# A change to a kernel

A Trainium2 kernel in raw Bass. Each change is traced through the code before it is run; then its result is given, and at the end why.

## The inputs

From the reference program:

~~~python
kernel_name = 'mk_adj_preln_d4_adj_64_9318b7'
~~~

The reference program's inputs, by name, type and shape:

~~~text
x: float32 [4096, 64]
adj: float32 [4096, 4096]
L0_gnn_t: float32 [1]
L1_gnn_W: float32 [2, 128, 64]
L2_gnn_weight: float32 [64, 64]
L2_gnn_bias: float32 [64]
L3_gnn_t: float32 [1]
L3_gnn_B: float32 [64, 64]
L3_gnn_W1: float32 [65, 256]
L3_gnn_b1: float32 [256]
L3_gnn_W2: float32 [256, 64]
L3_gnn_b2: float32 [64]
~~~

## The kernel

This version passes the check below. Parts that the changes do not touch are left out, as marked.

~~~python
from contextlib import ExitStack
import numpy as np
import concourse.bass as bass
from concourse import mybir
ALU = mybir.AluOpType
ACT = mybir.ActivationFunctionType
AX_X = mybir.AxisListType.X
F32 = mybir.dt.float32
F16 = mybir.dt.float16
BF16 = mybir.dt.bfloat16
U16 = mybir.dt.uint16
P = 128
N = 4096
D = 64
NT = N // P
W = 512
NC = N // W
TQ = 4
NQ = NT // TQ
BLK = TQ * W
EPS = 1e-5
PRO_GROUPS = 4
L0, L1A, L1B, L2, L3 = range(5)
SPLIT_SWEEPS = (L0, L1A, L1B, L3)
CACHED = (0, 4)
RINGED = (1, 2, 3, 5, 6, 7)
NR = len(RINGED)
SCALE = 4096.0
UNSCALE = 1.0 / (SCALE * SCALE)
NEIGH = 100
BIT = 128.0
L2_UNSCALE = 2.0 ** (127 - NEIGH) / SCALE
XW = 2 * D + 2
COLS = {}
_at = 0
for _name, _n in (("wagg0", D), ("wx0", D), ("wagg1", D), ("wx1", D), ("l2w", D), ("bT", D), ("w1", 256),
                  ("w2", 2 * D), ("w1t", 2), ("b1", 2), ("t", 1), ("bias", D), ("b2", D),
                  ("ident", P), ("joinA", D + 1), ("joinB", D + 1)):
    COLS[_name] = (_at, _at + _n)
    _at += _n
NCOLS = _at
LN_STEPS = 5
EPI_LINKS = {L0: 4 + LN_STEPS, L1A: 0, L1B: LN_STEPS, L2: LN_STEPS, L3: LN_STEPS + 5}
def loaded(p):
    if p == L0:
        return list(range(NQ))
    return list(reversed(RINGED)) if p == L2 else list(RINGED)
def slot_use(p, s, q):
    first = q < 4 if p != L2 else q >= 4
    return 2 * s + (0 if first else 1)
def split_no(p, c, q):
    if p == L0:
        return NQ * c + q
    before = {L1A: 0, L1B: 1, L3: 2}[p]
    return NQ * NC + NR * NC * before + NR * c + RINGED.index(q)
def ring_no(p, c, q):
    return NR * (NC * SPLIT_SWEEPS.index(p) + c) + RINGED.index(q)
def nat_no(p, c, i=0):
    return {L0: c, L1A: 8 + c, L1B: 16 + 2 * c + i, L2: 32 + 2 * c + i, L3: 48 + 2 * c + i}[p]
def tr_no(p, c, i=0):
    return {L1A: c, L1B: 8 + 2 * c + i, L2: 24 + c, L3: 32 + 3 * c + i}[p]
def row_no(p, c):
    return {L0: c, L1B: 8 + c, L2: 16 + c, L3: 24 + c}[p]
def ready_no(p, c):
    return {L0: 0, L2: NC}[p] + c
def h_no(p, c):
    return {L0: 0, L1B: NC, L2: 2 * NC, L3: 3 * NC}[p] + c
def x_no(p, c):
    return NC * p + c
def norm_no(p, c):
    return PRO_GROUPS + {L0: 0, L1B: NC, L2: 2 * NC, L3: 3 * NC}[p] + c
def link_base(p, c):
    return PROLOGUE_LINKS + sum(NC * EPI_LINKS[k] for k in range(p)) + EPI_LINKS[p] * c
PROLOGUE_LINKS = PRO_GROUPS * (LN_STEPS + 2)
HT_ACT = {L0: None, L1A: None, L1B: 6, L2: 6, L3: 5}
HT_PE = {L0: None, L1A: None, L1B: 5, L2: 5, L3: 4}
def sweep_steps(eng, step, finish):
    for p in range(5):
        step(p, 0, 0, (p - 1, NC - 1, 1) if p else None)
        start = 1
        if p == L0:
            step(p, 1, 1, (p, 0, 0))
            step(p, 2, 0, (p, 1, 1))
            start = 3
        with eng.Fori(start, NC - 1, 2) as c:
            step(p, c, 1, (p, c - 1, 0))
            step(p, c + 1, 0, (p, c, 1))
        step(p, NC - 1, 1, (p, NC - 2, 0))
    finish((L3, NC - 1, 1))
def gnn_kernel(nc, x_in, adj_in, wts_in, tri_in, out):
    x1_d = nc.dram_tensor("x1_rows", (P, NT * D), F32, kind="Internal").ap()
    x2_d = nc.dram_tensor("x2_rows", (P, NT * D), F32, kind="Internal").ap()
    x3_d = nc.dram_tensor("x3_rows", (P, NT * D), F32, kind="Internal").ap()
    rows_from = {L0: x_in, L1B: x1_d, L2: x2_d, L3: x3_d}
    rows_to = {L0: x1_d, L1B: x2_d, L2: x3_d, L3: out}
    with ExitStack() as ctx:
        def sb(name, shape, dt):
            return ctx.enter_context(nc.sbuf_tensor(name, shape, dt))
        def psum(name, shape, dt):
            return ctx.enter_context(nc.psum_tensor(name, shape, dt))
        def sem(name):
            return ctx.enter_context(nc.semaphore(name))
        cache = sb("cache", [P, NC * 2 * 2 * BLK], F16)
        ring = sb("ring", [P, 2, 2 * BLK], F16)
        land = sb("land", [P, 4, BLK], F32)
        X = [sb(f"X{i}", [P, NT * XW], F16) for i in range(2)]
        wts = sb("wts", [P, NCOLS], F32)
        ident16 = sb("ident16", [P, P], F16)
        ones16 = sb("ones16", [P, D + 2], F16)
        triA = sb("triA", [P, P], BF16)
        triB = sb("triB", [P, P], BF16)
        accS = sb("accS", [P, W], F32)
        accBS = sb("accBS", [P, W], F32)
        natS = sb("natS", [P, 4 * (D + 1)], F32)
        xin = sb("xin", [P, 4 * D], F32)
        zS = sb("zS", [P, 4 * D], F32)
        tS = sb("tS", [P, 4 * D], F32)
        hS = sb("hS", [P, 4 * D], F32)
        rowsum = sb("rowsum", [P, NT], F32)
        st = sb("st", [P, 16], F32)
        var = sb("var", [P, 8], F32)
        rstd = sb("rstd", [P, 8], F32)
        power = sb("power", [P, 8], F32)
        scale = sb("scale", [P, 1], F32)
        hbias = sb("hbias", [P, 2], F32)
        uS = ring[:, 0, :].bitcast(BF16)
        wS = ring[:, 1, :]
        hidS = land[:, 0, :]
        yS = land[:, 0, 2 * W:2 * W + 4 * D]
        x_all = cache[:, 15 * 2 * BLK:16 * 2 * BLK].bitcast(F32)
        pro = cache[:, 14 * 2 * BLK:15 * 2 * BLK].bitcast(F32)
        tri_f = cache[:, 13 * 2 * BLK:14 * 2 * BLK].bitcast(F32)
        accA = psum("accA", [P, 2, W], F32)
        spare = psum("spare", [P, 4, W], F32)
        nat = psum("nat", [P, W], F32)
        tr = psum("tr", [P, W], F32)
        landed = [sem(f"landed{i}") for i in range(4)]
        wts_in_s, tri_in_s, x_in_s = sem("wts_in"), sem("tri_in"), sem("x_in")
        hi_ready = sem("hi_ready")
        split_ready = sem("split_ready")
        ring_done = sem("ring_done")
        acc_evac, accb_evac = sem("acc_evac"), sem("accb_evac")
        nat_done, nat_evac, nat_used = sem("nat_done"), sem("nat_evac"), sem("nat_used")
        tr_done, tr_evac = sem("tr_done"), sem("tr_evac")
        h_ready = sem("h_ready")
        x_ready = sem("x_ready")
# ... lines 147 to 153 left out
        u_ready = sem("u_ready")
        tri_done = sem("tri_done")
        w_ready = sem("w_ready")
        w_used = sem("w_used")
        def wt(name, rows=P, lo=0, hi=None):
            a, b = COLS[name]
            return wts[0:rows, a + lo:(b if hi is None else a + hi)]
        def chunk_tiles(x, c, lo, n):
            v = x[:, bass.ds(c * (4 * XW), 4 * XW)].rearrange("p (t w) -> p t w", w=XW)
            return v[:, :, lo:lo + n]
        def tile(x, t, lo, n):
            return x[:, t * XW + lo:t * XW + lo + n]
        def cached(c, q, part, k=0, n=TQ):
            return cache[:, bass.ds(c * (4 * BLK) + ((q // 4) * 2 + part) * BLK + k * W, n * W)]
        def ringed(r, part, k=0, n=TQ):
            return ring[:, r % 2, part * BLK + k * W:part * BLK + (k + n) * W]
        def rows4(t):
            return t[:, 0:4 * D].rearrange("p (t d) -> p t d", d=D)
        def spread(col):
            return col.rearrange("p (t o) -> p t o", o=1).to_broadcast([P, col.shape[1], D])
        def over_tiles(name):
            return wt(name).rearrange("p (o d) -> p o d", o=1).to_broadcast([P, 4, D])
        block = ctx.enter_context(nc.Block())
        @block.sync
        def _(sp):
            sp.dma_start(x_all, x_in).then_inc(x_in_s, 16)
            sp.dma_start(wts[:, :], wts_in).then_inc(wts_in_s, 16)
            sp.dma_start(tri_f[:, 0:2 * P], tri_in).then_inc(tri_in_s, 16)
            def step(p, c, par, before):
                qs = loaded(p)
                for i, q in enumerate(qs):
                    if p == L0:
                        if i >= 4:
                            sp.wait_ge(split_ready, split_no(p, c, q - 4) + 1)
                        elif not (isinstance(c, int) and c == 0):
                            sp.wait_ge(split_ready, split_no(p, c - 1, q + 4) + 1)
                    else:
                        if i >= 3:
                            pp, pc, pq = p, c, qs[i - 3]
                        elif isinstance(c, int) and c == 0:
                            pp, pc = p - 1, NC - 1
                            pq = [b for b in loaded(pp) if b % 4 == q % 4][-1]
                        else:
                            pp, pc, pq = p, c - 1, qs[i + 3]
                        if pp == L2:
                            sp.wait_ge(u_ready, NT * pc + NT - TQ * pq)
                        else:
                            sp.wait_ge(split_ready, split_no(pp, pc, pq) + 1)
                    sp.dma_start(land[:, q % 4, :], adj_in[bass.ds(c * (NQ * P) + q * P, P), :])\
                        .then_inc(landed[q % 4], 16)
            sweep_steps(sp, step, lambda before: None)
        @block.gpsimd
        def _(pool):
            def inverse_root(number, ntile):
                pool.wait_ge(var_ready, number + 1)
                nc.gpsimd.tensor_tensor(rstd[:, 0:ntile], var[:, 0:ntile], power[:, 0:ntile], ALU.pow)\
                    .then_inc(rstd_ready, 1)
            def split_rows(p, c):
                nxt = X[(p + 1) % 2]
                hi, lo = chunk_tiles(nxt, c, 2, D), chunk_tiles(nxt, c, 2 + D, D)
                if p == L0:
                    pool.wait_ge(h_ready, h_no(p, c) + 1)
                    v = rows4(hS)
                elif p == L1A:
                    pool.wait_ge(x_ready, PRO_GROUPS + x_no(p, c))
                    pool.wait_ge(nat_evac, nat_no(p, c, 0) + 1)
                    nc.gpsimd.tensor_tensor(yS[:, :], natS[:, 0:4 * D], scale[:, 0:1].to_broadcast([P, 4 * D]), ALU.mult)\
                        .then_inc(nat_used, 1)
                    pool.wait_ge(nat_used, nat_no(p, c, 0) + 1)
                    v = rows4(yS)
                else:
                    pool.wait_ge(nat_evac, nat_no(p, c, 1) + 1)
                    v = rows4(natS)
                nc.gpsimd.tensor_copy(hi, v).then_inc(hi_rows, 1)
                pool.wait_ge(hi_rows, x_no(p, c) + 1)
                nc.gpsimd.tensor_tensor(lo, v, hi, ALU.subtract)\
                    .then_inc(x_ready if p in (L0, L1A) else nat_used, 1)
            def epilogue(e):
                p, c, par = e
                if p != L1A:
                    inverse_root(norm_no(p, c), 4)
                if p != L3:
                    split_rows(p, c)
            def step(p, c, par, before):
                if before:
                    epilogue(before)
            nc.gpsimd.memset(power[:, :], -0.5).then_inc(power_ready, 1)
            nc.gpsimd.memset(scale[:, :], SCALE).then_inc(power_ready, 1)
            pool.wait_ge(power_ready, 2)
            for g in range(PRO_GROUPS):
                inverse_root(g, 8)
            sweep_steps(pool, step, epilogue)
        @block.scalar
        def _(act):
            def xin_read(p, c):
                if p == L0:
                    act.wait_ge(rows_used, c + 1)
                else:
                    act.wait_ge(nat_used, nat_no(p, c, 0) + 1)
            def epilogue(at, e):
                p, c, par = e
                if at == 0 and p in rows_from:
                    if not (isinstance(c, int) and c == 0):
                        xin_read(p, c - 1)
                    elif p != L0:
                        xin_read({L1B: L0, L2: L1B, L3: L2}[p], NC - 1)
                    act.dma_start(xin[:, :], rows_from[p][:, bass.ds(c * (4 * D), 4 * D)]).then_inc(rows_in, 16)
                if at == 1:
                    if p == L2:
                        act.wait_ge(w_used, 16 * (c + 1))
                    else:
                        act.wait_ge(ring_done, ring_no(p, c, NQ - 1) + 1)
                    if not (isinstance(c, int) and c == 0 and p == L0):
                        act.wait_ge(nat_done, nat_no(p, c, 0))
                    nc.scalar.activation(accS[:, :], accA[:, par, :], ACT.Copy,
                                         scale=L2_UNSCALE if p == L2 else UNSCALE).then_inc(acc_evac, 1)
                    if p == L0:
                        nc.scalar.activation(accBS[0:D + 2, :], spare[0:D + 2, par, :], ACT.Copy, scale=UNSCALE)\
                            .then_inc(accb_evac, 1)
                    if p in (L1A, L1B):
                        act.wait_ge(tr_done, tr_no(p, c, 0) + 1)
                        nc.scalar.activation(accBS[:, :], tr[:, 0:W // 2].bitcast(F16), ACT.Copy, scale=1.0 / SCALE)\
                            .then_inc(tr_evac, 1)
                if at == 3:
                    n = nat_no(p, c, 0)
                    act.wait_ge(nat_done, n + 1)
                    if not (isinstance(n, int) and n == 0):
                        act.wait_ge(nat_used, n)
                    width = 4 * (D + 1) if p == L0 else 4 * D
                    nc.scalar.activation(natS[:, 0:width], nat[:, 0:width],
                                         ACT.Tanh if p in (L1A, L1B) else ACT.Copy).then_inc(nat_evac, 1)
                if at == HT_ACT[p]:
                    i = 1 if p == L1B else 0
                    act.wait_ge(tr_done, tr_no(p, c, i) + 1)
                    nc.scalar.activation(accBS[0:D, :], tr[0:D, :], ACT.Copy).then_inc(tr_evac, 1)
                if at == 7 and p in (L1B, L2):
                    n = nat_no(p, c, 1)
                    act.wait_ge(nat_done, n + 1)
                    act.wait_ge(nat_used, n)
                    nc.scalar.activation(natS[:, 0:4 * D], nat[:, 0:4 * D], ACT.Copy, scale=SCALE)\
                        .then_inc(nat_evac, 1)
                if p == L3 and at in (6, 7):
                    h = at - 6
                    act.wait_ge(tr_done, tr_no(p, c, 1 + h) + 1)
                    nc.scalar.activation(hidS[:, h * W:(h + 1) * W], tr[:, :], ACT.Tanh, bias=hbias[:, h:h + 1])\
                        .then_inc(tr_evac, 1)
                if p == L3 and at == 7:
                    n = nat_no(p, c, 1)
                    act.wait_ge(nat_done, n + 1)
                    act.wait_ge(nat_used, n)
                    nc.scalar.activation(natS[:, 0:4 * D], nat[:, 0:4 * D], ACT.Copy).then_inc(nat_evac, 1)
                if at == 7 and p in rows_to:
                    if p == L1B:
                        act.wait_ge(nat_used, nat_no(p, c, 0) + 1)
                    elif p == L3:
                        act.wait_ge(nat_used, nat_no(p, c, 1) + 1)
                    else:
                        act.wait_ge(rows_ready, ready_no(p, c) + 1)
                    act.dma_start(rows_to[p][:, bass.ds(c * (4 * D), 4 * D)], zS[:, :]).then_inc(rows_out, 16)
            def main(p, c, par, b):
                if p == L2:
                    for pair in (2 * b, 2 * b + 1):
                        act.wait_ge(tri_done, 16 * c + pair + 1)
                        if pair >= 4 or not (isinstance(c, int) and c == 0):
                            act.wait_ge(w_used, 16 * c + pair - 3)
                        k = pair % 2
                        nc.scalar.activation(wS[:, (pair % 4) * 2 * W:(pair % 4 + 1) * 2 * W].bitcast(U16),
                                             spare[:, 2 * k:2 * k + 2, :].rearrange("p a b -> p (a b)"), ACT.Relu)\
                            .then_inc(w_ready, 1)
                    return
                q = b
                if q not in loaded(p):
                    return
                s = NC * p + c
                act.wait_ge(landed[q % 4], (slot_use(p, s, q) + 1) * 16)
                if p == L0 and q in CACHED:
                    hi = cached(c, q, 0)
                else:
                    n = ring_no(p, c, q)
                    if not (isinstance(n, int) and n < 2):
                        act.wait_ge(ring_done, n - 1)
                    if p == L3 and isinstance(c, int) and c == 0 and q == RINGED[1]:
                        act.wait_ge(w_used, 16 * NC)
                    hi = ringed(RINGED.index(q), 0)
                nc.scalar.activation(hi, land[:, q % 4, :], ACT.Copy, scale=SCALE).then_inc(hi_ready, 1)
            def step(p, c, par, before):
                early = p == L2 and isinstance(c, int) and c == 0
                if early:
                    for b in range(NQ):
                        epilogue(b, before)
                for b in range(NQ):
                    main(p, c, par, b)
                    if before and not early:
                        epilogue(b, before)
            def finish(before):
                for b in range(NQ):
                    epilogue(b, before)
                act.wait_ge(rows_out, 16 * 4 * NC)
            act.wait_ge(const_ready, 1)
            sweep_steps(act, step, finish)
        @block.vector
        def _(dve):
            class Links:
                def __init__(self, base):
                    self.base, self.n = base, 0
                def wait(self):
                    dve.wait_ge(link, self.base + self.n)
                def __call__(self, ins):
                    ins.then_inc(link, 1)
                    self.n += 1
                    self.wait()
            def centre(L, z, t, s0, ntile):
                zv, tv, qv = (a.rearrange("p (t d) -> p t d", d=D) for a in (z, t, s0))
                L(nc.vector.tensor_reduce(st[:, 0:ntile], zv, AX_X, ALU.add))
                L(nc.vector.scalar_tensor_tensor(out=tv, in0=spread(st[:, 0:ntile]), scalar=-1.0 / D, in1=zv,
                                                 op0=ALU.mult, op1=ALU.add))
                L(nc.vector.tensor_tensor(qv, tv, tv, ALU.mult))
            def variance(L, s0, ntile):
                L(nc.vector.tensor_reduce(st[:, 8:8 + ntile], s0.rearrange("p (t d) -> p t d", d=D), AX_X, ALU.add))
                nc.vector.tensor_scalar(var[:, 0:ntile], st[:, 8:8 + ntile], D * EPS, None, ALU.add)\
                    .then_inc(var_ready, 1)
            def norm_relu(L, t, h, ntile, number, scale):
                tv = t.rearrange("p (t d) -> p t d", d=D)
                dve.wait_ge(rstd_ready, number + 1)
                L(nc.vector.tensor_tensor(tv, tv, spread(rstd[:, 0:ntile]), ALU.mult))
                return nc.vector.tensor_scalar(h, t, 0.0, scale * float(np.sqrt(D)), ALU.max, ALU.mult)
            links = {}
            def epilogue(at, e):
# ... lines 382 to 384 left out
                L = links[0]
# ... lines 386 to 389 left out
                def sums_in():
                    dve.wait_ge(nat_evac, n0 + 1)
                def rows_in_sbuf():
                    dve.wait_ge(rows_in, (k + 1) * 16)
                def rows_written():
                    if not (isinstance(k, int) and k == 0):
                        dve.wait_ge(rows_out, k * 16)
                if p == L0:
                    n5 = natS[:, 0:4 * (D + 1)].rearrange("p (t d) -> p t d", d=D + 1)
                    here = X[L0 % 2]
                    if at == 3:
                        sums_in()
                        if not (isinstance(c, int) and c == 0):
                            dve.wait_ge(x_ready, PRO_GROUPS + c)
                        L(nc.vector.tensor_tensor(rows4(hS), chunk_tiles(here, c, 2, D),
                                                  chunk_tiles(here, c, 2 + D, D), ALU.add))
# ... lines 406 to 418 left out
                    if at == 5:
                        dve.wait_ge(rows_ready, ready_no(p, c) + 1)
                        centre(L, zS[:, :], tS[:, :], hS[:, :], 4)
                    if at == 6:
                        variance(L, hS[:, :], 4)
                    if at == 7:
                        norm_relu(L, tS[:, :], hS[:, :], 4, norm_no(p, c), SCALE).then_inc(h_ready, 1)
                elif p in (L1B, L2):
                    if at == 3:
# ... lines 428 to 430 left out
                        new = zS if p == L1B else tS
                        nc.vector.tensor_tensor(new[:, :], xin[:, :], natS[:, 0:4 * D], ALU.add).then_inc(nat_used, 1)
                        dve.wait_ge(nat_used, n0 + 1)
                        if p == L2:
                            nc.vector.tensor_tensor(rows4(zS), rows4(tS), over_tiles("bias"), ALU.add)\
                                .then_inc(rows_ready, 1)
                            dve.wait_ge(rows_ready, ready_no(p, c) + 1)
                        centre(L, zS[:, :], tS[:, :], hS[:, :], 4)
                    if at == 4:
# ... lines 440 to 442 left out
                else:
                    if at == 1:
                        rows_in_sbuf()
                        dve.wait_ge(tr_evac, tr_no(p, c, 0))
                        centre(L, xin[:, :], tS[:, :], hS[:, :], 4)
                    if at == 2:
# ... lines 449 to 451 left out
                    if at == 4:
# ... lines 453 to 458 left out
                        sums_in()
                        nc.vector.tensor_tensor(tS[:, :], xin[:, :], natS[:, 0:4 * D], ALU.add).then_inc(nat_used, 1)
                        dve.wait_ge(nat_used, n0 + 1)
                        L(nc.vector.tensor_tensor(tS[:, :], tS[:, :], yS[:, :], ALU.add))
                        L(nc.vector.tensor_tensor(rows4(yS), rows4(tS), over_tiles("b2"), ALU.add))
                    if at == 7:
                        rows_written()
                        dve.wait_ge(nat_evac, nat_no(p, c, 1) + 1)
                        nc.vector.tensor_tensor(zS[:, :], yS[:, :], natS[:, 0:4 * D], ALU.add).then_inc(nat_used, 1)
            def main(p, c, par, b):
                if p == L2:
                    q = NQ - 1 - b
                    if q not in CACHED:
                        dve.wait_ge(landed[q % 4], (slot_use(p, NC * p + c, q) + 1) * 16)
                    for i in range(TQ):
                        k = TQ - 1 - i
                        t = TQ * b + i
                        src = cached(c, q, 0, k, 1) if q in CACHED else land[:, q % 4, k * W:(k + 1) * W]
                        u = uS[:, (t % 8) * W:(t % 8 + 1) * W]
                        if t >= 8 or not (isinstance(c, int) and c == 0):
                            dve.wait_ge(tri_done, 16 * c + (t - 7) // 2 + 1)
                        if t == 0:
                            nc.vector.tensor_scalar(u, src, 0.0, None, ALU.not_equal).then_inc(u_ready, 1)
                        else:
                            dve.wait_ge(u_ready, NT * c + t)
                            prev = uS[:, ((t - 1) % 8) * W:((t - 1) % 8 + 1) * W]
                            nc.vector.scalar_tensor_tensor(out=u, in0=src, scalar=0.0, in1=prev,
                                                           op0=ALU.not_equal, op1=ALU.add).then_inc(u_ready, 1)
                    return
                q = b
                if q not in loaded(p):
                    return
                n = split_no(p, c, q)
                dve.wait_ge(hi_ready, n + 1)
                if p == L0 and q in CACHED:
                    hi, lo = cached(c, q, 0), cached(c, q, 1)
                else:
                    hi, lo = ringed(RINGED.index(q), 0), ringed(RINGED.index(q), 1)
                nc.vector.scalar_tensor_tensor(out=lo, in0=land[:, q % 4, :], scalar=SCALE, in1=hi,
                                               op0=ALU.mult, op1=ALU.subtract).then_inc(split_ready, 1)
            def step(p, c, par, before):
                early = p == L2 and isinstance(c, int) and c == 0
                first = p == L0 and isinstance(c, int) and c == 0
                if early:
                    for b in range(NQ):
                        epilogue(b, before)
                for b in range(NQ):
                    if first and b % 2 == 0:
                        prologue_group(b // 2)
                    main(p, c, par, b)
                    if before and not early:
                        epilogue(b, before)
            def finish(before):
                for b in range(NQ):
                    epilogue(b, before)
            def prologue_group(g):
                L = Links(g * (LN_STEPS + 2))
                n = 8 * D
                z, t, s0 = x_all[:, g * n:(g + 1) * n], pro[:, 0:n], pro[:, n:2 * n]
                centre(L, z, t, s0, 8)
                variance(L, s0, 8)
                L(norm_relu(L, t, s0, 8, g, SCALE))
                v = X[0][:, g * 8 * XW:(g + 1) * 8 * XW].rearrange("p (t w) -> p t w", w=XW)
                sv = s0.rearrange("p (t d) -> p t d", d=D)
                L(nc.vector.tensor_copy(v[:, :, 2:2 + D], sv))
                nc.vector.tensor_tensor(v[:, :, 2 + D:2 + 2 * D], sv, v[:, :, 2:2 + D], ALU.subtract)\
                    .then_inc(x_ready, 1)
            dve.wait_ge(wts_in_s, 16)
            dve.wait_ge(tri_in_s, 16)
            dve.wait_ge(x_in_s, 16)
            nc.vector.tensor_copy(ident16[:, :], wt("ident"))
            nc.vector.tensor_copy(triA[:, :], tri_f[:, 0:P])
# ... lines 531 to 539 left out
        def _(pe):
            def nat_free(n):
                if not (isinstance(n, int) and n == 0):
                    pe.wait_ge(nat_evac, n)
            def tr_free(n):
                if not (isinstance(n, int) and n == 0):
                    pe.wait_ge(tr_evac, n)
            def acc_ordinal(p, c):
                return NC * p + c
            def epilogue(at, e):
                p, c, par = e
                if at == 0 and p in (L1A, L1B):
# ... lines 552 to 558 left out
                if at == 1:
                    n = nat_no(p, c, 0)
                    nat_free(n)
                    pe.wait_ge(acc_evac, acc_ordinal(p, c) + 1)
                    if p == L0:
                        pe.wait_ge(accb_evac, c + 1)
                        for j in range(4):
                            o = nat[:, j * (D + 1):(j + 1) * (D + 1)]
# ... lines 567 to 569 left out
                    elif p in (L1A, L1B):
                        pe.wait_ge(tr_evac, tr_no(p, c, 0) + 1)
                        k = 0 if p == L1A else 1
                        for j in range(4):
# ... lines 574 to 582 left out
                if at == HT_PE[p]:
                    n = tr_no(p, c, 1 if p == L1B else 0)
                    tr_free(n)
                    pe.wait_ge(h_ready, h_no(p, c) + 1)
                    for j in range(4):
                        last = nc.tensor.matmul(tr[0:D, j * P:(j + 1) * P], hS[:, j * D:(j + 1) * D], wt("ident"),
                                                start=True, stop=True)
                    last.then_inc(tr_done, 1)
                if at == 6 and p in (L1B, L2):
                    n = nat_no(p, c, 1)
                    nat_free(n)
                    pe.wait_ge(tr_evac, tr_no(p, c, 1 if p == L1B else 0) + 1)
                    w = wt("l2w" if p == L1B else "bT", D)
                    for j in range(4):
# ... lines 597 to 605 left out
                if at == 7 and p == L3:
                    n = nat_no(p, c, 1)
                    nat_free(n)
                    pe.wait_ge(tr_evac, tr_no(p, c, 2) + 1)
                    for j in range(4):
                        for h in range(2):
                            last = nc.tensor.matmul(nat[:, j * D:(j + 1) * D],
                                                    hidS[:, h * W + j * P:h * W + (j + 1) * P],
                                                    wt("w2", P, h * D, (h + 1) * D), start=(h == 0), stop=(h == 1))
                    last.then_inc(nat_done, 1)
            def main(p, c, par, b, before):
                x = X[p % 2]
                if p == L2:
                    for pair in (2 * b, 2 * b + 1):
                        triangle(c, pair)
                        if pair >= 2:
                            weigh(c, par, pair - 2)
                        elif before[0] == L2:
                            weigh(before[1], before[2], 14 + pair)
                    return
                q = b
                inring = q in RINGED
                if q in loaded(p):
                    pe.wait_ge(split_ready, split_no(p, c, q) + 1)
                if isinstance(c, int) and c == 0:
                    if p == L3:
                        pe.wait_ge(nat_used, nat_no(L2, q, 1) + 1)
                    else:
                        pe.wait_ge(x_ready, q // 2 + 1 if p == L0 else PRO_GROUPS + NC * (p - 1) + q + 1)
                for k in range(TQ):
                    t = TQ * q + k
                    first, end = t == 0, t == NT - 1
                    if inring:
                        hi, lo = (ringed(RINGED.index(q), part, k, 1) for part in range(2))
                    else:
                        hi, lo = (cached(c, q, part, k, 1) for part in range(2))
                    acc = accA[:, par, :]
                    both = tile(x, t, 2, 2 * D)
                    nc.tensor.matmul(acc, both, hi, start=first, stop=end and p == L0)
                    if p == L0:
                        accb = spare[0:D + 2, par, :]
                        nc.tensor.matmul(accb, tile(x, t, 0, D + 2), lo, start=first, stop=False)
                        last = nc.tensor.matmul(accb, ones16[:, :], hi, start=False, stop=end)
                    else:
                        last = nc.tensor.matmul(acc, both, lo, start=False, stop=end)
                if inring:
                    last.then_inc(ring_done, 1)
            def triangle(c, pair):
                pe.wait_ge(u_ready, NT * c + 2 * pair + 2)
                if pair >= 2 or not (isinstance(c, int) and c == 0):
                    pe.wait_ge(w_ready, 16 * c + pair - 1)
                for i in range(2):
                    t = 2 * pair + i
                    o = spare[:, 2 * (pair % 2) + i, :]
                    last = nc.tensor.matmul(o, triA[:, :], uS[:, (t % 8) * W:(t % 8 + 1) * W],
                                            start=True, stop=(t == 0))
                    if t:
                        last = nc.tensor.matmul(o, triB[:, :], uS[:, ((t - 1) % 8) * W:((t - 1) % 8 + 1) * W],
                                                start=False, stop=True)
                last.then_inc(tri_done, 1)
            def weigh(c, par, pair):
                pe.wait_ge(w_ready, 16 * c + pair + 1)
                for i in range(2):
                    t = 2 * pair + i
                    w = wS[:, ((pair % 4) * 2 + i) * W:((pair % 4) * 2 + i + 1) * W].bitcast(BF16)
                    last = nc.tensor.matmul(accA[:, par, :], tile(X[L2 % 2], NT - 1 - t, 2, 2 * D), w,
                                            start=(t == 0), stop=(t == NT - 1))
                last.then_inc(w_used, 1)
            def step(p, c, par, before):
                early = p == L2 and isinstance(c, int) and c == 0
                if early:
                    for b in range(NQ):
                        epilogue(b, before)
                    pe.wait_ge(nat_used, nat_no(L1B, NC - 1, 1) + 1)
                s = NC * p + c
                if not (isinstance(c, int) and c < 2 and p == L0):
                    pe.wait_ge(acc_evac, s - 1)
                    if p == L0:
                        pe.wait_ge(accb_evac, s - 1)
                if p == L3 and isinstance(c, int) and c == 0:
                    for pair in (14, 15):
                        weigh(before[1], before[2], pair)
                for b in range(NQ):
                    main(p, c, par, b, before)
                    if before and not early:
                        epilogue(b, before)
            def finish(before):
                for b in range(NQ):
                    epilogue(b, before)
            pe.wait_ge(const_ready, 1)
            sweep_steps(pe, step, finish)
def kernel(x, adj, L0_gnn_t, L1_gnn_W, L2_gnn_weight, L2_gnn_bias, L3_gnn_t, L3_gnn_B, L3_gnn_W1,
           L3_gnn_b1, L3_gnn_W2, L3_gnn_b2):
    import concourse.bacc as bacc
    from concourse.bass_utils import run_bass_kernel_spmd
    def host(a):
        return np.asarray(a)
    x_rows = np.ascontiguousarray(host(x).reshape(NT, P, D).transpose(1, 0, 2)).reshape(P, NT * D)
    blocks = np.ascontiguousarray(host(adj).reshape(NC, W, NQ, TQ, P).transpose(0, 2, 4, 3, 1))
    blocks = blocks.reshape(NC * NQ * P, BLK)
    wts = np.zeros((P, NCOLS), np.float32)
    def put(name, a):
        lo, hi = COLS[name]
        wts[0:a.shape[0], lo:hi] = a
    for k in range(2):
        for h in range(2):
            lo, hi = COLS[f"wagg{k}"]
            wts[h * D:(h + 1) * D, lo:hi] = host(L1_gnn_W)[k, 0:D]
            lo, hi = COLS[f"wx{k}"]
            wts[h * D:(h + 1) * D, lo:hi] = host(L1_gnn_W)[k, D:2 * D]
    put("l2w", host(L2_gnn_weight))
    put("bT", host(L3_gnn_B).T)
    put("w1", host(L3_gnn_W1)[0:D])
    put("w2", host(L3_gnn_W2).reshape(2, P, D).transpose(1, 0, 2).reshape(P, 2 * D))
    put("w1t", host(L3_gnn_W1)[D].reshape(2, P).T)
    put("b1", host(L3_gnn_b1).reshape(2, P).T)
    put("t", np.broadcast_to(host(L3_gnn_t).reshape(1, 1), (P, 1)))
    put("bias", np.broadcast_to(host(L2_gnn_bias).reshape(1, D), (P, D)))
    put("b2", np.broadcast_to(host(L3_gnn_b2).reshape(1, D), (P, D)))
    put("ident", np.eye(P, dtype=np.float32))
    eye = np.eye(D, dtype=np.float32)
    put("joinA", np.concatenate([np.concatenate([eye, eye], 0), np.zeros((P, 1), np.float32)], 1))
    join_b = np.zeros((P, D + 1), np.float32)
    join_b[2:2 + D, 0:D] = eye
    join_b[0, D] = 1.0
    put("joinB", join_b)
    i, j = np.arange(P)[:, None], np.arange(P)[None, :]
    tri_a = np.where(i > j, -BIT, np.where(i == j, NEIGH * BIT, 0.0)).astype(np.float32)
    tri_b = np.float32(-BIT) - tri_a
    tri = np.concatenate([tri_a, tri_b], 1)
    nc = bacc.Bacc("TRN2", target_bir_lowering=False, num_devices=1)
    arrays = {"x_rows": x_rows, "adj_blocks": blocks, "weights": wts, "triangles": tri}
    args = [nc.dram_tensor(n, a.shape, mybir.dt.from_np(a.dtype), kind="ExternalInput").ap()
            for n, a in arrays.items()]
    out = nc.dram_tensor("out_rows", (P, NT * D), F32, kind="ExternalOutput").ap()
    gnn_kernel(nc, *args, out)
    r = run_bass_kernel_spmd(nc, [arrays], core_ids=[0])
    got = r.results[0]["out_rows"]
    return np.ascontiguousarray(got.reshape(P, NT, D).transpose(1, 0, 2)).reshape(N, D)
~~~

## The check

Each version is built for the chip and then run in the instruction-level simulator with its race detector on. The run must end, and the outputs must be finite and agree with the reference within bounds. A version can fail by a data race, a semaphore race, a deadlock, NaN or inf, wrong values, a read of memory that it has not written, or a refusal by the build. The simulator fills memory that was never written with NaN and refuses most reads of bytes that still belong to an earlier tile. The race detector takes semaphore waits and drains, with what follows from them, as order. Queue order serves between TensorE's matmuls and transposes, except in the row-tile case below; on another engine it does not order a compute instruction's write after an earlier compute instruction's read, whatever the distance. It also counts as data races, when nothing orders them, two engines on one PSUM bank and 32-partition quadrant, reads included; two matmuls from different row tiles of one tiling mode into one bank and quadrant; and two Pool instructions in which different Q7 cores both read or both write the same 16 partitions, the cores being counted from each operand's start partition. A wait on an engine's compute instruction covers its earlier compute instructions. Most reads of SBUF or PSUM bytes last written under another tensor's name are refused, padding included.

## Change 1, to the kernel above

~~~diff
--- before.py
+++ after.py
@@ -15,16 +15,19 @@
 NT = N // P
 W = 512
 NC = N // W
-TQ = 4
+TQ = 2
 NQ = NT // TQ
 BLK = TQ * W
 EPS = 1e-5
 PRO_GROUPS = 4
 L0, L1A, L1B, L2, L3 = range(5)
 SPLIT_SWEEPS = (L0, L1A, L1B, L3)
-CACHED = (0, 4)
-RINGED = (1, 2, 3, 5, 6, 7)
+CACHED = tuple(range(0, NQ, 4))
+RINGED = tuple(q for q in range(NQ) if q % 4)
 NR = len(RINGED)
+LAND = 8
+LANDR = 6
+RING = 4
 SCALE = 4096.0
 UNSCALE = 1.0 / (SCALE * SCALE)
 NEIGH = 100
@@ -46,7 +49,7 @@
         return list(range(NQ))
     return list(reversed(RINGED)) if p == L2 else list(RINGED)
 def slot_use(p, s, q):
-    first = q < 4 if p != L2 else q >= 4
+    first = q < LAND if p != L2 else q >= LAND
     return 2 * s + (0 if first else 1)
 def split_no(p, c, q):
     if p == L0:
@@ -100,9 +103,9 @@
             return ctx.enter_context(nc.psum_tensor(name, shape, dt))
         def sem(name):
             return ctx.enter_context(nc.semaphore(name))
-        cache = sb("cache", [P, NC * 2 * 2 * BLK], F16)
-        ring = sb("ring", [P, 2, 2 * BLK], F16)
-        land = sb("land", [P, 4, BLK], F32)
+        cache = sb("cache", [P, NC * len(CACHED) * 2 * BLK], F16)
+        ring = sb("ring", [P, RING, 2 * BLK], F16)
+        land = sb("land", [P, LAND, BLK], F32)
         X = [sb(f"X{i}", [P, NT * XW], F16) for i in range(2)]
         wts = sb("wts", [P, NCOLS], F32)
         ident16 = sb("ident16", [P, P], F16)
@@ -123,18 +126,18 @@
         power = sb("power", [P, 8], F32)
         scale = sb("scale", [P, 1], F32)
         hbias = sb("hbias", [P, 2], F32)
-        uS = ring[:, 0, :].bitcast(BF16)
-        wS = ring[:, 1, :]
+        uS = ring[:, 0:2, :].rearrange("p a n -> p (a n)").bitcast(BF16)
+        wS = ring[:, 2:4, :].rearrange("p a n -> p (a n)")
         hidS = land[:, 0, :]
-        yS = land[:, 0, 2 * W:2 * W + 4 * D]
-        x_all = cache[:, 15 * 2 * BLK:16 * 2 * BLK].bitcast(F32)
-        pro = cache[:, 14 * 2 * BLK:15 * 2 * BLK].bitcast(F32)
-        tri_f = cache[:, 13 * 2 * BLK:14 * 2 * BLK].bitcast(F32)
+        yS = land[:, 4, 0:4 * D]
+        x_all = cache[:, 15 * NT * P:16 * NT * P].bitcast(F32)
+        pro = cache[:, 14 * NT * P:15 * NT * P].bitcast(F32)
+        tri_f = cache[:, 13 * NT * P:14 * NT * P].bitcast(F32)
         accA = psum("accA", [P, 2, W], F32)
         spare = psum("spare", [P, 4, W], F32)
         nat = psum("nat", [P, W], F32)
         tr = psum("tr", [P, W], F32)
-        landed = [sem(f"landed{i}") for i in range(4)]
+        landed = [sem(f"landed{i}") for i in range(LAND)]
         wts_in_s, tri_in_s, x_in_s = sem("wts_in"), sem("tri_in"), sem("x_in")
         hi_ready = sem("hi_ready")
         split_ready = sem("split_ready")
@@ -164,9 +167,9 @@
         def tile(x, t, lo, n):
             return x[:, t * XW + lo:t * XW + lo + n]
         def cached(c, q, part, k=0, n=TQ):
-            return cache[:, bass.ds(c * (4 * BLK) + ((q // 4) * 2 + part) * BLK + k * W, n * W)]
+            return cache[:, bass.ds(c * (len(CACHED) * 2 * BLK) + ((q // 4) * 2 + part) * BLK + k * W, n * W)]
         def ringed(r, part, k=0, n=TQ):
-            return ring[:, r % 2, part * BLK + k * W:part * BLK + (k + n) * W]
+            return ring[:, r % RING, part * BLK + k * W:part * BLK + (k + n) * W]
         def rows4(t):
             return t[:, 0:4 * D].rearrange("p (t d) -> p t d", d=D)
         def spread(col):
@@ -183,24 +186,24 @@
                 qs = loaded(p)
                 for i, q in enumerate(qs):
                     if p == L0:
-                        if i >= 4:
-                            sp.wait_ge(split_ready, split_no(p, c, q - 4) + 1)
+                        if i >= LAND:
+                            sp.wait_ge(split_ready, split_no(p, c, q - LAND) + 1)
                         elif not (isinstance(c, int) and c == 0):
-                            sp.wait_ge(split_ready, split_no(p, c - 1, q + 4) + 1)
+                            sp.wait_ge(split_ready, split_no(p, c - 1, q + LAND) + 1)
                     else:
-                        if i >= 3:
-                            pp, pc, pq = p, c, qs[i - 3]
+                        if i >= LANDR:
+                            pp, pc, pq = p, c, qs[i - LANDR]
                         elif isinstance(c, int) and c == 0:
                             pp, pc = p - 1, NC - 1
-                            pq = [b for b in loaded(pp) if b % 4 == q % 4][-1]
+                            pq = [b for b in loaded(pp) if b % LAND == q % LAND][-1]
                         else:
-                            pp, pc, pq = p, c - 1, qs[i + 3]
+                            pp, pc, pq = p, c - 1, qs[i + LANDR]
                         if pp == L2:
                             sp.wait_ge(u_ready, NT * pc + NT - TQ * pq)
                         else:
                             sp.wait_ge(split_ready, split_no(pp, pc, pq) + 1)
-                    sp.dma_start(land[:, q % 4, :], adj_in[bass.ds(c * (NQ * P) + q * P, P), :])\
-                        .then_inc(landed[q % 4], 16)
+                    sp.dma_start(land[:, q % LAND, :], adj_in[bass.ds(c * (NQ * P) + q * P, P), :])\
+                        .then_inc(landed[q % LAND], 16)
             sweep_steps(sp, step, lambda before: None)
         @block.gpsimd
         def _(pool):
@@ -312,42 +315,42 @@
                     act.dma_start(rows_to[p][:, bass.ds(c * (4 * D), 4 * D)], zS[:, :]).then_inc(rows_out, 16)
             def main(p, c, par, b):
                 if p == L2:
-                    for pair in (2 * b, 2 * b + 1):
-                        act.wait_ge(tri_done, 16 * c + pair + 1)
-                        if pair >= 4 or not (isinstance(c, int) and c == 0):
-                            act.wait_ge(w_used, 16 * c + pair - 3)
-                        k = pair % 2
-                        nc.scalar.activation(wS[:, (pair % 4) * 2 * W:(pair % 4 + 1) * 2 * W].bitcast(U16),
-                                             spare[:, 2 * k:2 * k + 2, :].rearrange("p a b -> p (a b)"), ACT.Relu)\
-                            .then_inc(w_ready, 1)
+                    pair = b
+                    act.wait_ge(tri_done, 16 * c + pair + 1)
+                    if pair >= 4 or not (isinstance(c, int) and c == 0):
+                        act.wait_ge(w_used, 16 * c + pair - 3)
+                    k = pair % 2
+                    nc.scalar.activation(wS[:, (pair % 4) * 2 * W:(pair % 4 + 1) * 2 * W].bitcast(U16),
+                                         spare[:, 2 * k:2 * k + 2, :].rearrange("p a b -> p (a b)"), ACT.Relu)\
+                        .then_inc(w_ready, 1)
                     return
                 q = b
                 if q not in loaded(p):
                     return
                 s = NC * p + c
-                act.wait_ge(landed[q % 4], (slot_use(p, s, q) + 1) * 16)
+                act.wait_ge(landed[q % LAND], (slot_use(p, s, q) + 1) * 16)
                 if p == L0 and q in CACHED:
                     hi = cached(c, q, 0)
                 else:
                     n = ring_no(p, c, q)
-                    if not (isinstance(n, int) and n < 2):
-                        act.wait_ge(ring_done, n - 1)
-                    if p == L3 and isinstance(c, int) and c == 0 and q == RINGED[1]:
+                    if not (isinstance(n, int) and n < RING):
+                        act.wait_ge(ring_done, n - RING + 1)
+                    if p == L3 and isinstance(c, int) and c == 0 and q == RINGED[2]:
                         act.wait_ge(w_used, 16 * NC)
                     hi = ringed(RINGED.index(q), 0)
-                nc.scalar.activation(hi, land[:, q % 4, :], ACT.Copy, scale=SCALE).then_inc(hi_ready, 1)
+                nc.scalar.activation(hi, land[:, q % LAND, :], ACT.Copy, scale=SCALE).then_inc(hi_ready, 1)
             def step(p, c, par, before):
                 early = p == L2 and isinstance(c, int) and c == 0
                 if early:
-                    for b in range(NQ):
-                        epilogue(b, before)
+                    for at in range(8):
+                        epilogue(at, before)
                 for b in range(NQ):
                     main(p, c, par, b)
-                    if before and not early:
-                        epilogue(b, before)
+                    if b % 2 and before and not early:
+                        epilogue(b // 2, before)
             def finish(before):
-                for b in range(NQ):
-                    epilogue(b, before)
+                for at in range(8):
+                    epilogue(at, before)
                 act.wait_ge(rows_out, 16 * 4 * NC)
             act.wait_ge(const_ready, 1)
             sweep_steps(act, step, finish)
@@ -469,11 +472,11 @@
                 if p == L2:
                     q = NQ - 1 - b
                     if q not in CACHED:
-                        dve.wait_ge(landed[q % 4], (slot_use(p, NC * p + c, q) + 1) * 16)
+                        dve.wait_ge(landed[q % LAND], (slot_use(p, NC * p + c, q) + 1) * 16)
                     for i in range(TQ):
                         k = TQ - 1 - i
                         t = TQ * b + i
-                        src = cached(c, q, 0, k, 1) if q in CACHED else land[:, q % 4, k * W:(k + 1) * W]
+                        src = cached(c, q, 0, k, 1) if q in CACHED else land[:, q % LAND, k * W:(k + 1) * W]
                         u = uS[:, (t % 8) * W:(t % 8 + 1) * W]
                         if t >= 8 or not (isinstance(c, int) and c == 0):
                             dve.wait_ge(tri_done, 16 * c + (t - 7) // 2 + 1)
@@ -494,23 +497,23 @@
                     hi, lo = cached(c, q, 0), cached(c, q, 1)
                 else:
                     hi, lo = ringed(RINGED.index(q), 0), ringed(RINGED.index(q), 1)
-                nc.vector.scalar_tensor_tensor(out=lo, in0=land[:, q % 4, :], scalar=SCALE, in1=hi,
+                nc.vector.scalar_tensor_tensor(out=lo, in0=land[:, q % LAND, :], scalar=SCALE, in1=hi,
                                                op0=ALU.mult, op1=ALU.subtract).then_inc(split_ready, 1)
             def step(p, c, par, before):
                 early = p == L2 and isinstance(c, int) and c == 0
                 first = p == L0 and isinstance(c, int) and c == 0
                 if early:
-                    for b in range(NQ):
-                        epilogue(b, before)
+                    for at in range(8):
+                        epilogue(at, before)
                 for b in range(NQ):
-                    if first and b % 2 == 0:
-                        prologue_group(b // 2)
+                    if first and b % 4 == 0:
+                        prologue_group(b // 4)
                     main(p, c, par, b)
-                    if before and not early:
-                        epilogue(b, before)
+                    if b % 2 and before and not early:
+                        epilogue(b // 2, before)
             def finish(before):
-                for b in range(NQ):
-                    epilogue(b, before)
+                for at in range(8):
+                    epilogue(at, before)
             def prologue_group(g):
                 L = Links(g * (LN_STEPS + 2))
                 n = 8 * D
@@ -616,22 +619,22 @@
             def main(p, c, par, b, before):
                 x = X[p % 2]
                 if p == L2:
-                    for pair in (2 * b, 2 * b + 1):
-                        triangle(c, pair)
-                        if pair >= 2:
-                            weigh(c, par, pair - 2)
-                        elif before[0] == L2:
-                            weigh(before[1], before[2], 14 + pair)
+                    pair = b
+                    triangle(c, pair)
+                    if pair >= 2:
+                        weigh(c, par, pair - 2)
+                    elif before[0] == L2:
+                        weigh(before[1], before[2], 14 + pair)
                     return
                 q = b
                 inring = q in RINGED
                 if q in loaded(p):
                     pe.wait_ge(split_ready, split_no(p, c, q) + 1)
-                if isinstance(c, int) and c == 0:
+                if isinstance(c, int) and c == 0 and q % 2 == 0:
                     if p == L3:
-                        pe.wait_ge(nat_used, nat_no(L2, q, 1) + 1)
+                        pe.wait_ge(nat_used, nat_no(L2, q // 2, 1) + 1)
                     else:
-                        pe.wait_ge(x_ready, q // 2 + 1 if p == L0 else PRO_GROUPS + NC * (p - 1) + q + 1)
+                        pe.wait_ge(x_ready, q // 4 + 1 if p == L0 else PRO_GROUPS + x_no(p - 1, q // 2) + 1)
                 for k in range(TQ):
                     t = TQ * q + k
                     first, end = t == 0, t == NT - 1
@@ -674,8 +677,8 @@
             def step(p, c, par, before):
                 early = p == L2 and isinstance(c, int) and c == 0
                 if early:
-                    for b in range(NQ):
-                        epilogue(b, before)
+                    for at in range(8):
+                        epilogue(at, before)
                     pe.wait_ge(nat_used, nat_no(L1B, NC - 1, 1) + 1)
                 s = NC * p + c
                 if not (isinstance(c, int) and c < 2 and p == L0):
@@ -687,11 +690,11 @@
                         weigh(before[1], before[2], pair)
                 for b in range(NQ):
                     main(p, c, par, b, before)
-                    if before and not early:
-                        epilogue(b, before)
+                    if b % 2 and before and not early:
+                        epilogue(b // 2, before)
             def finish(before):
-                for b in range(NQ):
-                    epilogue(b, before)
+                for at in range(8):
+                    epilogue(at, before)
             pe.wait_ge(const_ready, 1)
             sweep_steps(pe, step, finish)
 def kernel(x, adj, L0_gnn_t, L1_gnn_W, L2_gnn_weight, L2_gnn_bias, L3_gnn_t, L3_gnn_B, L3_gnn_W1,
~~~

### Trace

1. The diff, hunk by hunk.
- Constants: `TQ` 2, so NQ = 16, BLK = 1024; CACHED = (0,4,8,12), RINGED the other twelve, NR = 12; LAND 8, LANDR 6, RING 4.
- `slot_use`: threshold LAND.
- `cache`, `ring`, `land` reshaped; `uS`, `wS`, `yS`, `x_all`, `pro`, `tri_f` re-cut; eight `landed` semaphores.
- `cached`, `ringed`: new strides.
- Sync step: slot q % 8, look-back 8 and 6.
- Scalar main and step: one pair per b, wait `n - RING + 1`, `w_used` wait at RINGED[2], epilogue at odd b.
- Vector: slot q % 8, prologue at b % 4 == 0, epilogue at odd b.
- Tensor: one pair per b, `x_ready`/`nat_used` waits on even q, epilogue at odd b.

2. Space and views. `cache` 8·4·2·1024 = 65536 elements, `ring` 4·2048 = 8192, `land` 8·1024: all equal to the old sizes. NT·P = 4096 = the old 2·BLK, so `x_all`, `pro`, `tri_f` keep their bytes. `uS` is flat 0..4095 and `wS` 4096..8191 of `ring`, both contiguous. `hidS` is 1024 floats, the 2·W it needs. `yS` moves to slot 4. Outside L0 only RINGED blocks are loaded, and their q % 8 lies in {1,2,3,5,6,7}, so slots 0 and 4 are free there. Four more semaphores stay below the 256 on the core, of which some are reserved.

3. Is `yS` in slot 4 ordered after L0's last use? Its first printed write is the Pool multiply of (L1A,0), behind `x_ready` and `nat_evac` ≥ 9. That evacuation follows ScalarE's `ring_done` wait for (L1A,0,15), which follows TensorE's `split_ready` wait there. VectorE's split of (L0,7,12), the last reader of slot 4, is an earlier VectorE instruction, and ScalarE's own read precedes it through `hi_ready`. Ordered.

4. Cache over prologue data. Chunk 6 covers 49152..57343 and chunk 7 covers 57344..65535, as before. `tri_f` (53248) is now written at (6, q=8), `pro` and `x_all` in chunk 7. ScalarE's write there follows `landed`, whose DMA followed a `split_ready` count of chunk 5 or later, long after the prologue groups in chunk 0.

5. Sync waits. L0: q ≥ 8 waits for the split of q−8; q < 8 waits for (c−1, q+8). Same slot both times. Ringed order 1,2,3,5,6,7,9,10,11,13,14,15: qs[i−6] = q−8 and qs[i+6] = q+8, the same slot. L2 reversed 15,14,13,11,10,9,7,...: i=6, q=7 waits on pq=15, `u_ready` ≥ 32c + 32 − 30 = 32c+2, the two tiles t=0,1 of b=0. For i=0, pq=7 of c−1: 32(c−1)+18; q=7 is b=8, t=16,17, count 18. At (L2,0), q=15 waits for the split of (L1B,7,15). At (L3,0), q=1: the last of reversed RINGED with remainder 1 is 1, wait 224+30; q=1 is b=14, t=28,29. All agree. At (L1A,0), q=1 waits for (L0,7,9).

6. `landed` counts. Each ringed slot takes two DMAs per chunk in every sweep, so use 2s or 2s+1 holds. In L2 q ≥ 8 comes first, as `slot_use` says. Slots 0 and 4 are counted only in L0, where s = c. Each DMA waits for the consumer of the previous one in its slot, so only one is in flight per semaphore.

7. Ring reuse. NR = 12 is a multiple of 4, so the slot is n % 4. `ring_done` ≥ n−3 means uses 0..n−4 are finished, and n−4 held the slot. With literal n < 4 the wait is skipped; c is a literal for 0, 1, 2 in L0, so no negative value arises. VectorE's `lo` write follows `hi_ready`, which follows that wait.

8. L1B to L2. VectorE's first eight `u` writes, after the early epilogue of (L1B,7), hit slots 0 and 1, last read by TensorE at n-indices 8 and 9. The epilogue's `nat_evac` wait lies in left-out lines 428 to 430 (partly left out: epilogue). `wS` writes follow ScalarE's early `ring_done` wait for (L1B,7,15).

9. L2 to L3. Uses n = 288.. of L3 chunk 0: q=1 goes to slot 0, q=2 to slot 1, q=3 to slot 2, q=5 to slot 3. `ring_done` ≥ 285 is long met. Is slot 0 or 1 written while `uS` is still read? ScalarE waited `tri_done` ≥ 128 at pair 15 of chunk 7, so all triangles are finished. These followed `u_ready` ≥ 256, which covers VectorE's `prev` reads. Slots 2 and 3 are `wS`: q=3 = RINGED[2] waits `w_used` ≥ 128, and q=5 comes later on the same queue. TensorE issues pairs 14 and 15 before main at (L3,0), needing only `acc_evac` and `w_ready` ≥ 128. No cycle, no gap.

10. L2 inner order. VectorE at b waits `tri_done` ≥ 16c + (t−7)//2 + 1, t = 2b+i as before in t. TensorE runs triangle(b), then weigh(b−2); ScalarE does pair b. The pair sequence is unchanged; epilogue `at` comes after pair 2at+1, where it came before. At at=0/1, `w_used` ≥ 16(c+1) is needed at at=1, after b=3; weighs 14 and 15 of the earlier chunk are issued at b=0,1. Met.

11. TensorE's X waits at c=0. L0: q=0,2 need 1 group (tiles 0..7); q=4 (tiles 8,9) needs 2; q=12 needs 4. Odd q uses tiles of the same group as q−1. VectorE runs group g at b=4g before its split, so no cycle. L1A and L1B: q uses tiles 2q, 2q+1, chunk q//2; the wait 4 + 8(p−1) + q//2 + 1 is the old value per chunk. The last, q=14, needs chunk 7, whose epilogue runs within this very step. When is it finished? In (L1A,0), `h_ready` for (L0,7) comes at VectorE's at=7, issued after main b=15. TensorE's wait stands at q=14.

12. Is that a cycle? VectorE must pass main b=15 before at=7. Its split of q=15 needs `hi_ready`, so ScalarE must copy q=15 (ring index 11, n = 96+11 = 107), which waits `ring_done` ≥ 104: uses up to 103, index 7, q=10. TensorE finishes q=10 and q=13 before q=14. The DMA for q=15 needs the split of q=7. TensorE's epilogues up to at=6 precede q=14; ScalarE's at=6 precedes main 15, and for L0 only at=0, 1, 3 act. VectorE then reaches at=7, Pool gives `rstd_ready`, then `x_ready` reaches 12. No cycle.

13. Same for (L1B,0): Pool's split of (L1A,7) needs only `nat_evac` from at=3. For (L3,0): q=14 waits `nat_used` ≥ nat_no(L2,7,1)+1 = 48. Pool needs `nat_evac` ≥ 48 from ScalarE's at=7, after its main 15, which needs `ring_done` through q=10. `nat_done` comes from TensorE's at=6, after b=13, before q=14. ScalarE's at=6 evacuation of `tr` follows b=13 there, but TensorE's at=6 needs it: ScalarE main 13 needs only q=7 finished and `tr_done` from at=5. Free of cycles.

14. Values. The host reshape uses NQ and TQ, giving rows of BLK = 1024 with tile k at k·W; t = 2q+k matches. In L2, q = 15−b, k = 1−i gives tile 31−t, as `weigh` reads. `ring_no(p, c, NQ - 1)` finds 15 in RINGED. Start and stop flags follow t and are unchanged.

15. Weighing. No count disagrees and no cycle appeared. The riskiest new accesses are ScalarE's L3 writes into slots 2 and 3 over `wS`, closed by `act.wait_ge(w_used, 16 * NC)` at RINGED[2], and `yS` in slot 4, closed in step 3. The remaining risk lies in the unprinted epilogue lines. The forecast is a pass.

Verdict before the run: it passes the check (chance of passing: 88 in 100).

### Result

The version passed the check.

## Why change 1 passed

A near version failed with a data race:

~~~text
RaceCondition: Single-core race (core 0)
READ(land) without proper synchronization with prior op WRITE(land) that updates landed3 to 784, but this READ only waited on landed3 >= 768. The prior op is SDMA packets on HWDGE queue of SP (qSPDynamicHW) engines 0,1,2,3,4,5,6,7,8,9,10,11,12,13,14,15 (#326 on engine 0).
Prior Instruction I-1137 :  SP DMACopy wait:S[split_ready]>=317 out=[dt.float32@land_set+3072:[[8192, 128], [1, 1024]]] in=[dt.float32@adj_blocks_set+1441792:[[1024, 128], [1, 1024]]] queue=qSPDynamicHW mode=Copy oob_is_err=True cce_op=AluOpType.bypass single_packet=False ant_dge_precooked=True  update:S[landed3]+=16
[cut]
~~~

From that version to this one:

~~~diff
--- before.py
+++ after.py
@@ -477,5 +477,5 @@
                         k = TQ - 1 - i
                         t = TQ * b + i
-                        src = cached(c, q, 0, k, 1) if q in CACHED else land[:, q % 4, k * W:(k + 1) * W]
+                        src = cached(c, q, 0, k, 1) if q in CACHED else land[:, q % LAND, k * W:(k + 1) * W]
                         u = uS[:, (t % 8) * W:(t % 8 + 1) * W]
                         if t >= 8 or not (isinstance(c, int) and c == 0):
~~~

Widening `land` from 4 slots to `LAND` = 8 holds only if the DMA, the `landed` wait and the read name the same slot. This rule comes from the code. The Trainium skill, "DMA: Bandwidth & Descriptors", adds that only a wait on a DMA's full completion count orders its data. In L2 VectorE waits on `landed[q % LAND]`, and `src` reads `land[:, q % LAND, k * W:(k + 1) * W]`.

The near version kept `q % 4` in `src`. I-1137 writes at +3072, slot 3, from offset 1441792 = 11·128·1024, so chunk 0, q = 11. Its wait 317 is `split_no(L1B, 7, 11) + 1` = 128 + 96 + 84 + 8 + 1, which places it in L2. That is use 48 of `landed3`, 49·16 = 784. The 768 is the last L1B use, reaching VectorE through `hi_ready`.

The message is cut before the reader. It is likely the `not_equal` for q = 15, which waits on `landed[7]` but reads slot 15 % 4 = 3. With four slots, wait and read both used `q % 4` and agreed. The near read would also take the wrong block; not run. The pass settles nothing about the chip.

The trace in hindsight. Steps 5 and 6 come nearest to it; their slot counts recount correctly. No step set the L2 `src` slot against its `landed` wait; step 1 only listed "slot q % 8".

Step 12, "for L0 only at=0, 1, 3 act": ScalarE also issues the `rows_to` DMA at `at == 7`, after main 15. Step 13, "needs only `nat_evac`": Pool also waits `x_ready` ≥ 4 + 15 = 19, `nat_used` and `hi_rows`, all raised by Pool itself at that point. Step 13's "ScalarE main 13 needs only q=7 finished" likewise omits that copy's `landed[5]` wait, whose DMA follows the split of q = 5. None of these creates a cycle.

Step 8 rested on left-out epilogue lines; the pass settles that doubt for the simulator.

To carry over. When the slot count of a landing buffer changes, list every `land[...]` and `landed[...]` index, conditional expressions included, and check that writer, wait and reader use one modulus for a block where old and new differ, such as q = 15.
